# A change to a kernel

A Trainium2 kernel in raw Bass. Each change is traced through the code before it is run; then its result is given, and at the end why.

## The inputs

The reference program's inputs, by name, type and shape:

~~~text
x: float32 [1, 1024, 128]
ctx_1024: float32 [1, 6404, 128]
g_xattn: float32 [1]
g_ffn: float32 [1]
L0_xattn_Wq: float32 [128, 128]
L0_xattn_Wkv: float32 [16, 128]
L0_xattn_Wc: float32 [128, 128]
L0_ffn_rW1: float32 [128, 512]
L0_ffn_rb1: float32 [512]
L0_ffn_rW2: float32 [512, 512]
L0_ffn_rb2: float32 [512]
L0_ffn_rW3: float32 [512, 8]
L0_ffn_rb3: float32 [8]
L0_ffn_eW1: float32 [8, 128, 512]
L0_ffn_eb1: float32 [8, 512]
L0_ffn_eW2: float32 [8, 512, 128]
L0_ffn_eb2: float32 [8, 128]
~~~

## The kernel

This version passes the check below. Parts that the changes do not touch are left out, as marked.

~~~python
from contextlib import ExitStack
import concourse.bass as bass
from concourse import mybir
F32 = mybir.dt.float32
F32R = mybir.dt.float32r
BF16 = mybir.dt.bfloat16
U32 = mybir.dt.uint32
ALU = mybir.AluOpType
ACT = mybir.ActivationFunctionType
AX = mybir.AxisListType
P = 128
D = 128
TOK = 1024
NT = TOK // P
M = 6404
PAIRS = M // 2
NKV = -(-PAIRS // P)
TAIL = PAIRS - (NKV - 1) * P
H, DH = 16, 8
HALF = 512
NL = TOK // HALF
SCALE = 1.0 / (DH ** 0.5)
EPS = 1e-5
HID = 4 * D
KH = HID // P
E, TOPK = 8, 2
CAP = int(TOK / E * 1.25)
SLOTS = E * CAP
NS = SLOTS // P
NG, GH = 4, 4
RS = 32
W = 256
NQ = TOK // W
TQ = W // P
HB = HALF // W
NCH = 8
CH_ENDS = [2 * -(-PAIRS * (c + 1) // (2 * NCH)) for c in range(NCH)]
CHUNKS = [(0 if c == 0 else CH_ENDS[c - 1], CH_ENDS[c]) for c in range(NCH)]
CHUNK = max(e - b for b, e in CHUNKS)
MID = CHUNKS[NCH // 2][0]
NKG = -(-PAIRS // HALF)
LOWEST = -3.0e38
SEARCHED = NT - 2
STEP = CHUNKS[1][1] - CHUNKS[1][0]
LEAD = 5
FAR = 16384.0
def program(nc, x, ctx_mem, g_xattn, g_ffn, Wq, Wkv, Wc, rW1, rb1, rW2, rb2, rW3, rb3, eW1, eb1, eW2, eb2, out):
# ... lines 48 to 51 left out
    with ExitStack() as stack:
        def sb(name, shape, dt=F32):
            return stack.enter_context(nc.sbuf_tensor(name, shape, dt))
        def sem(name):
            return stack.enter_context(nc.semaphore(name))
        ps = stack.enter_context(nc.psum_tensor("ps", [P, 8 * HALF], F32))
        def bank(b, n=1):
            return ps[:, b * HALF:(b + n) * HALF]
# ... lines 60 to 63 left out
        consts = sb("consts", [P, HALF])
        C_WQ, C_WC, C_WKV, C_B, C_ROW = 0, 128, 256, 272, 320
# ... lines 66 to 86 left out
        def sba(name, shape, dt=F32):
            return attention.enter_context(nc.sbuf_tensor(name, shape, dt))
# ... lines 89 to 98 left out
        kd_blk = sba("kd_blk", [P, GH, HALF], F32R)
        q_rows = sba("q_rows", [P, NG, TOK], F32R)
        with ExitStack() as early:
            gain = early.enter_context(nc.sbuf_tensor("gain", [P, 3, CHUNK], F32))
            q_nat = early.enter_context(nc.sbuf_tensor("q_nat", [P, NT, D], F32))
            sel_hi = early.enter_context(nc.sbuf_tensor("sel_hi", [P, H, RS], F32R))
            sel_lo = early.enter_context(nc.sbuf_tensor("sel_lo", [P, H, RS], F32R))
            pick_p = early.enter_context(nc.sbuf_tensor("pick_p", [P, NT, P], BF16))
        k_blk = sba("k_blk", [P, GH, TOK], F32R)
# ... lines 108 to 118 left out
        at = sba("at", [P, 2], U32)
# ... lines 120 to 125 left out
        id_row = sba("id_row", [P, TOK])
# ... lines 127 to 148 left out
        weight_v = sba("weight_v", [P, NT])
        k_a = sba("k_a", [P, 2, P], F32R)
        rr = sba("rr", [P, 1])
        ge = sba("ge", [P, 8])
        k_low = sba("k_low", [P, 1])
        k_sgn = sba("k_sgn", [P, 1])
        k_one = sba("k_one", [P, 1])
        v_ext = sba("v_ext", [P, NT, RS])
        mx = sba("mx", [P, NT, H])
        nm_hi = shared[0:H, 0:TOK]
        nm_lo = shared[0:H, TOK:2 * TOK]
        kd_a = shared[:, 2 * TOK:2 * TOK + HALF]
        chosen = kd_blk[:].bitcast(F32)[:, 0:2, 0:CHUNK]
        m_rows = [nc.dram_tensor(f"m_rows{i}", [P * NCH, CHUNK], F32) for i in range(SEARCHED)]
        kv_flat = kv_nat[:].rearrange("p t two d -> p (t two d)")
        m_all = (kv_flat[:, 0:PAIRS], kv_flat[:, PAIRS:2 * PAIRS])
        probs = [s[:, 0:GH * W].rearrange("p (j l) -> p j l", j=GH)
                 for s in (kv_flat, kv_flat[:, GH * W:], kv_flat[:, 20 * W:], id_row)]
        av = kv_flat[:, 8 * W:16 * W].rearrange("p (a g l) -> p a g l", a=2, g=NG)
        mem = kv_flat[:, 16 * W:16 * W + TOK].rearrange("p (t d) -> p t d", t=NT)
        memT = kv_flat[:, 16 * W + TOK:16 * W + 2 * TOK]
        memT_d = kv_flat[:, 16 * W + 2 * TOK:16 * W + 2 * TOK + HALF]
        rise = kv_flat[:, 16 * W:16 * W + 4 * HALF].rearrange("p (b k) -> p b k", b=4)
        rden = sba("rden", [P, H])
        att = sba("att", [P, D])
        attT = sba("attT", [P, P])
        attention.close()
        routed = sb("routed", [P, NS, D])
        dT = sb("dT", [P, SLOTS])
        hh = sb("hh", [P, 2, KH, CAP])
        eoT = sb("eoT", [P, SLOTS])
        with ExitStack() as hidden:
            h1 = hidden.enter_context(nc.sbuf_tensor("h1", [P, KH, TOK], F32))
            h2 = hidden.enter_context(nc.sbuf_tensor("h2", [P, KH, TOK], F32))
        get = sb("get", [P, NS, TOK], F32R)
        r8 = sb("r8", [P, NT, E])
        m8 = sb("m8", [P, NT, 8])
# ... lines 186 to 220 left out
        xn_rows = nc.dram_tensor("xn_rows", [TOK, D], F32)
# ... lines 222 to 231 left out
        s_qhi = sem("q_hi_ready"); s_qlo = sem("q_lo_ready")
        s_kvT = sem("kv_transposed"); s_khi = sem("kvt_hi_ready"); s_klo = sem("kvt_lo_ready")
        s_sc = sem("scores_ready"); s_scd = sem("score_gains_product"); s_rl = sem("gains_ready"); s_qn = sem("q_nat_ready"); s_pair = [sem("pair0_gathered"), sem("pair1_gathered")]; s_kd = sem("pairs_differenced"); s_qnp = sem("q_nat_product"); s_dots = sem("pair_products_ready"); s_kz = sem("key_blocks_zeroed"); s_scu = sem("scores_used"); s_idx = sem("idx_ready")
        s_diag = sem("diag_ready"); s_row = sem("id_row_product"); s_rowc = sem("id_row_copied")
        s_q4 = sem("q_rows_product"); s_qa = sem("q_rows_ready"); s_cr = sem("best_chunk_ready"); s_mst = [sem(f"m_rows_stored{i}") for i in range(SEARCHED)]; s_ch = [sem("chunk0_gathered"), sem("chunk1_gathered")]; s_own = sem("own_row_ready"); s_at = sem("winning_pair_ready"); s_dot = sem("dot_ready"); s_hits = sem("hits_ready")
        s_first = sem("first_ready"); s_slot = sem("slots_product"); s_pk = sem("picks_ready")
        s_rows = sem("rows_product"); s_count = sem("row_count_ready"); s_idxc = sem("row_list_ready")
        s_mem = [sem(f"mem_gathered{j}") for j in range(4)]
        s_mT = sem("mem_transposed"); s_mTs = sem("memT_copied"); s_mkv = sem("mkv_product")
        s_ka = sem("keys_rounded"); s_kb = sem("mkv_ready"); s_md = sem("memT_differences"); s_kdp = sem("key_differences_product"); s_kda = sem("key_differences_rounded"); s_kdb = sem("key_difference_blocks"); s_p1d = sem("rises_product"); s_p1r = sem("rises_ready")
        s_p1 = sem("logits_for_max_ready"); s_p1u = sem("logits_for_max_used")
        s_nmrow = [sem(f"minus_max_row{L}") for L in range(NQ)]
        s_lg = sem("logits_ready"); s_ex = sem("probs_ready"); s_avd = sem("av_done"); s_avc = sem("av_copied")
        s_avT = sem("av_transposed"); s_att = sem("att_ready"); s_attT = sem("att_transposed"); s_attTs = sem("attT_copied")
        s_wc = sem("projected"); s_x1 = sem("x1_ready")
        s_dve = sem("dve_step"); s_dveb = sem("dve_attention_step"); s_pool = sem("pool_step")
        s_h1 = sem("h1_products"); s_h1s = sem("h1_ready"); s_h2 = sem("h2_products"); s_h2s = sem("h2_ready")
        s_rz = sem("router_columns_zeroed"); s_rp = sem("router_chunk_products"); s_rps = sem("router_chunks_copied"); s_fold = sem("fold_ready")
        s_r = sem("router_logits"); s_m8 = sem("router_sorted"); s_e8 = sem("router_exp")
# ... lines 251 to 259 left out
        KV_PIECE = 5
# ... lines 261 to 264 left out
        def item_of(e, k):
            return KH * e + k + turned_for[e].stop
        def item_of_turn(t):
            e = next(e for e in range(E) if t in turned_for[e])
            return KH * e + t
        combine_at = lambda i: ((0, 1, 2, 7)[i // 2] * HALF + (i % 2) * 2 * D)
        def turned_by(c):
            return 2 * -(-CHUNKS[c][1] // HALF)
        def turns_at(c):
            upto = [4, 6, 8, 10, 11, 13, 2 * NKG, 2 * NKG]
            return range(upto[c - 1], upto[c])
        def max_jobs(T):
            jobs, together = [], 2 if T <= 4 else 1
            for i in range(NT):
                h, mine = 0, []
                while h < H:
                    w = together if i < TQ or i == TQ and len(mine) <= LEAD else 1
                    mine.append((i, (h // GH, h % GH, h % GH + w)))
                    h += w
                if i:
                    mine.insert(1, (i - 1, None))
                jobs += mine
            return jobs + [(NT - 1, None)]
        def opening_of(T):
            return max_turns(T)[0] + LEAD
        def by_rise(T, m):
            return max_jobs(T)[m][1] is not None and m < opening_of(T)
        def places(T, m):
            return 4 if m < opening_of(T) else 3 if T <= 4 else 2
        def job_bank(T, m):
            return m % places(T, m) * (1 if m >= opening_of(T) and T <= 4 else 2)
        def logit_banks(T):
            return (3, 4, 5) if T <= 4 else (4, 5)
        def weighed_at(T, u):
            b = 3 if T == 3 else 2
            return range(u - b, u) if u and u % b == 0 and u <= NQ * NG * T else range(0)
        def rises_before(T, m):
            return sum(by_rise(T, k) for k in range(m))
        def max_turns(T):
            jobs = max_jobs(T)
            return [jobs.index((TQ * (q + 1) - 1, None)) + 1 for q in range(NQ)]
        def jobs_at(T, step):
            first, last = opening_of(T), (NQ - 1) * NG * T - 2
            def upto(x):
                return first + -(-(len(max_jobs(T)) - first) * min(x + 1, last) // last)
            return range(0 if step < 0 else upto(step - 1), upto(step))
        HIDDEN_AT = {0: [(1, 0)], 1: [(1, 1), (1, 2)], 2: [(1, 3)], 4: [(2, 0)], 6: [(2, 1)], 8: [(2, 2)]}
        def by_count(eng, emit):
            with eng.register("rows_" + str(eng.engine).split(".")[-1]) as reg:
                eng.wait_ge(s_count, 1)
                eng.reg_load(reg, n_rows[0:1, 0:1])
                n = eng.snap(reg, min_val=1, max_val=TOK)
                with eng.If(n <= 3 * P):
                    emit(3)
                with eng.Else():
                    with eng.If(n <= 4 * P):
                        emit(4)
                    with eng.Else():
                        emit(NT)
# ... lines 324 to 365 left out
        def _(pool):
            n = [0]
            def link(ins):
                n[0] += 1
                ins.then_inc(s_pool, 1)
                pool.wait_ge(s_pool, n[0])
# ... lines 372 to 417 left out
            def gather_chunk(i):
                b2 = i % 2
                pool.wait_ge(s_cr, i + 1)
                pool.wait_ge(s_mst[i], 16 * NCH)
                pool.indirect_dma_start(out=chosen[:, b2, :], out_offset=None, in_=m_rows[i][:, :],
                                        in_offset=bass.IndirectOffsetOnAxis(ap=chunk_row[:, b2:b2 + 1], axis=0)
                                        ).then_inc(s_ch[b2], 16)
            def gather_pair(i):
                b2 = i % 2
                pool.wait_ge(s_at, i + 1)
                pool.indirect_dma_start(out=pair[:, b2, :], out_offset=None, in_=kv_pairs,
                                        in_offset=bass.IndirectOffsetOnAxis(ap=at[:, b2:b2 + 1], axis=0)
                                        ).then_inc(s_pair[b2], 16)
            def products_of(i):
                b2 = i % 2
                pool.wait_ge(s_pair[b2], 16 * (i // 2 + 1))
                link(pool.tensor_tensor(pair[:, b2, D:], pair[:, b2, D:], pair[:, b2, 0:D], ALU.subtract))
                pool.wait_ge(s_qn, i // 4 + 1)
                pool.tensor_tensor(pair[:, b2, 0:D], pair[:, b2, D:], q_nat[:, i, :], ALU.mult).then_inc(s_dots, 1)
            def index_of(i):
                link(pool.tensor_copy(at_f[:], at[:, i % 2:i % 2 + 1]))
                pool.wait_ge(s_dot, i + 1)
                link(pool.tensor_scalar(odd[:], dot[:, i % 2:i % 2 + 1], 0.0, None, ALU.is_gt))
                link(pool.tensor_scalar(idxf[:, i:i + 1], at_f[:], 2.0, odd[:, 0:1], ALU.mult, ALU.add))
                if i:
                    pool.wait_ge(s_row, i)
                pool.tensor_scalar(diag[:], ident[:], idxf[:, i:i + 1], None, ALU.mult).then_inc(s_diag, 1)
            def own_row(i):
                pool.wait_ge(s_rowc, i + 1)
                if i:
                    pool.wait_ge(s_hits, i)
                pool.tensor_tensor(own[:], id_row[:, i * P:(i + 1) * P], not_earlier[:], ALU.add).then_inc(s_own, 1)
            def first_of(i):
                pool.wait_ge(s_hits, i + 1)
                link(pool.tensor_tensor(hits_a[:, i:i + 1], hits_a[:, i:i + 1], hits_b[:, i:i + 1], ALU.add))
                link(pool.tensor_scalar(first[:, i:i + 1], hits_a[:, i:i + 1], 0.0, None, ALU.is_equal))
                pool.tensor_tensor(seen_f[:, i + 1:i + 2], seen_f[:, i:i + 1], first[:, i:i + 1], ALU.add
                                   ).then_inc(s_first, 1)
                pool.wait_ge(s_first, i + 1)
# ... lines 457 to 468 left out
                else:
                    index_of(i - 1)
                if i >= 2:
                    first_of(i - 2)
                if i == NT - 1:
                    own_row(i - 1)
                if i >= SEARCHED:
                    gather_pair(i)
            first_of(NT - 2)
            pool.memset(kd_blk[:].bitcast(F32), 0.0)
            def gather(T):
                pool.wait_ge(s_idxc, 1)
                for t in range(T):
                    if t >= 4:
                        pool.wait_ge(s_mT, t - 3)
                    pool.indirect_dma_start(out=mem[:, t, :], out_offset=None, in_=kv,
                                            in_offset=bass.IndirectOffsetOnAxis(ap=row_u[:, t:t + 1], axis=0)
                                            ).then_inc(s_mem[t % 4], 16)
                    if t == 2:
                        pool.memset(k_blk[:].bitcast(F32)[:, :, 0:T * P], 0.0).then_inc(s_kz, 1)
            by_count(pool, gather)
            for half in range(NL):
                pool.wait_ge(s_ve, NL + half + 1)
                t = slice(4 * half, 4 * half + 4)
                pool.tensor_tensor(rstd[:, t], var_eps[:, t], minus_half[:, t], ALU.pow).then_inc(s_rstd, 1)
            pool.wait_ge(s_x1, NT)
            link(pool.iota(tok1_i8[:], pattern=[[P, NT]], base=1, channel_multiplier=1))
            link(pool.tensor_copy(tok1[:], tok1_i8[:]))
            for k in range(4):
# ... lines 498 to 514 left out
        def _(act):
# ... lines 516 to 525 left out
            act.wait_ge(s_cT, 1)
            act.copy(consts[:, 0:D], ps[:, 3 * HALF:3 * HALF + D]).then_inc(s_cs, 1)
            def round_kv(jobs):
                for k in jobs:
                    g, part = divmod(k, 2)
                    act.wait_ge(s_kvT, k + 1)
                    cols = slice(g * HALF, min((g + 1) * HALF, PAIRS))
                    act.copy(kvt_hi[part][:, cols], ps[:, (6 + part) * HALF:(6 + part) * HALF + cols.stop - cols.start]
                             ).then_inc(s_khi, 1)
            def copy_turned(half):
                act.wait_ge(s_xT, half + 1)
                act.copy(xnT[:, half * HALF:(half + 1) * HALF], bank(q_bank[half])).then_inc(s_xTs, 1)
            def round_q(half):
                act.wait_ge(s_qp, half + 1)
                act.copy(q_hi[:, half * HALF:(half + 1) * HALF], bank(q_bank[half])).then_inc(s_qhi, 1)
            def copy_q_nat(half):
                act.wait_ge(s_qnp, half + 1)
                act.copy(q_nat[:, 4 * half:4 * half + 4, :], bank(6).rearrange("p (t e) -> p t e", t=4)).then_inc(s_qn, 1)
            round_kv([0])
            copy_turned(0)
# ... lines 546 to 548 left out
            def index_row(i):
                act.wait_ge(s_row, i + 1)
                act.copy(id_row[:, i * P:(i + 1) * P], ps[:, 6 * HALF:6 * HALF + P]).then_inc(s_rowc, 1)
            def side_jobs(i):
                g, half = (i - 1) // NL, (i - 1) % NL
                act.wait_ge(s_q4, i)
                act.copy(q_rows[:, g, half * HALF:(half + 1) * HALF], bank(7)).then_inc(s_qa, 1)
            for i in range(NT):
                for c, (start, end) in enumerate(CHUNKS):
# ... lines 558 to 575 left out
                if i == 0:
                    copy_q_nat(0)
                    act.wait_ge(s_cT, 2)
                    act.copy(consts[:, D:C_ROW + 10], ps[:, 7 * HALF + D:7 * HALF + C_ROW + 10]).then_inc(s_cs, 1)
                    act.wait_ge(s_cs, 2)
                    act.activation(gates[:], consts[:, C_ROW + E:C_ROW + E + 2], ACT.Tanh).then_inc(s_cs, 1)
                    act.wait_ge(s_const, 5)
                    act.copy(wk_rep[:, :, 0:3 * DH].rearrange("p j (r d) -> p j r d", r=3),
# ... lines 584 to 586 left out
                    for r in (0, 2):
                        act.copy(sel_hi[:, :, r * DH:(r + 1) * DH], head_dims).then_inc(s_cs, 1)
                    act.copy(sel_lo[:, :, DH:2 * DH], head_dims).then_inc(s_cs, 1)
            side_jobs(NT)
            index_row(NT - 2)
            index_row(NT - 1)
            def hidden_rows(layer, half, k):
                src, done, to, c = ((s_h1, s_h1s, h1, C_B + E * KH) if layer == 1 else
                                    (s_h2, s_h2s, h2, C_B + E * KH + KH))
                n = KH * half + k
                act.wait_ge(src, n + 1)
                act.activation(to[:, k, half * HALF:(half + 1) * HALF], bank(n % 4), ACT.Relu,
                               bias=consts[:, c + k:c + k + 1]).then_inc(done, 1)
            def attention_act(T):
                for t in range(T + 1):
                    if t < T:
                        act.wait_ge(s_mT, t + 1)
                        act.copy(memT[:, t * P:(t + 1) * P], ps[:, (t % 2) * HALF:(t % 2) * HALF + P]).then_inc(s_mTs, 1)
                    if t:
                        act.wait_ge(s_mkv, t)
                        if t >= 3:
                            act.wait_ge(s_kb, t - 2)
                        b = 2 + (t - 1) % 2
                        act.activation(k_a[:, (t - 1) % 2, :], ps[:, b * HALF:b * HALF + P], ACT.Identity,
                                       scale=k_sgn[:, 0:1], bias=k_one[:, 0:1]).then_inc(s_ka, 1)
                act.wait_ge(s_kdp, 1)
                act.activation(kd_a[:, 0:T * P // 2], ps[:, 0:T * P // 2], ACT.Identity, scale=k_sgn[:, 0:1]
                               ).then_inc(s_kda, 1)
                steps, n = NG * T, 0
                def rise_of(m):
                    if by_rise(T, m):
                        act.wait_ge(s_p1d, rises_before(T, m) + 1)
                        w = (2 if T <= 4 else 1) * T * P // 2
                        b = (job_bank(T, m) + 1) * HALF
                        act.activation(rise[:, m % 4, 0:w], ps[:, b:b + w], ACT.Relu).then_inc(s_p1r, 1)
                for m in jobs_at(T, -1):
                    rise_of(m)
                def copy_av(group):
                    q, g = divmod(group, NG)
                    act.wait_ge(s_avd, (group + 1) * T)
                    if q >= 2:
                        act.wait_ge(s_avT, TQ * (q - 1))
                    act.copy(av[:, q % 2, g, :], ps[:, 6 * HALF:6 * HALF + W]).then_inc(s_avc, 1)
                for period in range(1, NQ + 2):
                    for s in range(steps):
                        if period == NQ + 1 and s - 1 in HIDDEN_AT and s != 3:
                            for layer, k in HIDDEN_AT[s - 1]:
                                hidden_rows(layer, 0, k)
                        if period >= 2 and s >= 3 and (s - 3) % 4 == 0 and (s - 3) // 4 < TQ:
                            act.wait_ge(s_attT, TQ * (period - 2) + (s - 3) // 4 + 1)
                            act.copy(attT[:], ps[:, 7 * HALF:7 * HALF + P]).then_inc(s_attTs, 1)
                        take = jobs_at(T, (period - 1) * steps + s) if period <= NQ else ()
                        if period <= NQ:
                            u = (period - 1) * steps + s
                            if u >= len(probs):
                                act.wait_ge(s_avd, u - len(probs) + 1)
                            for b in range(GH // HB):
                                act.wait_ge(s_lg, n + 1)
                                act.activation(probs[u % len(probs)][:, b * HB:(b + 1) * HB, :], bank(logit_banks(T)[n % len(logit_banks(T))]), ACT.Exp,
                                               scale=SCALE).then_inc(s_ex, 1)
                                n += 1
                                for m in (take[(len(take) + 1) // 2:] if b else take[:(len(take) + 1) // 2]):
                                    rise_of(m)
                        u = (period - 1) * steps + s
                        if u and s % T == 0 and u // T <= NQ * NG:
                            copy_av(u // T - 1)
                        if period == NQ + 1 and s == 0:
                            act.wait_ge(s_xT, NL + 1)
                            act.copy(xnT[:, 0:HALF], bank(4)).then_inc(s_xTs, 1)
                        if period == NQ + 1 and s == 3:
                            for layer, k in HIDDEN_AT[s - 1]:
                                hidden_rows(layer, 0, k)
            by_count(act, attention_act)
            hidden_rows(2, 0, 3)
            act.wait_ge(s_xT, NL + 2)
            act.copy(xnT[:, HALF:], bank(5)).then_inc(s_xTs, 1)
            for k in range(KH):
                hidden_rows(1, 1, k)
# ... lines 665 to 668 left out
            for e in range(E + 2):
                for t in (turned_for[e] if e < E else ()):
                    act.wait_ge(s_dT, t + 1)
                    b = (3 + item_of_turn(t) % 2) * HALF
                    act.copy(dT[:, t * P:(t + 1) * P], ps[:, b:b + P]).then_inc(s_dTs, 1)
                for k in (range(KH) if e < E else ()):
                    if k == 0 and e >= 2:
# ... lines 676 to 678 left out
                    act.activation(hh[:, e % 2, k, :], ps[:, b * HALF:b * HALF + CAP], ACT.Relu,
                                   bias=consts[:, C_B + KH * e + k:C_B + KH * e + k + 1]).then_inc(s_e1s, 1)
                if e >= 2 and e - 2 in groups:
                    act.wait_ge(s_iw, 1)
                    act.wait_ge(s_eT, groups.index(e - 2) + 1)
                    for n, t in enumerate(done_with[e - 2]):
                        act.activation(eo[:, t, 0, :], ps[:, 6 * HALF + n * P:6 * HALF + (n + 1) * P], ACT.Identity,
                                       scale=info[:, 1, t:t + 1]).then_inc(s_eh, 1)
        @block.vector
        def _(dve):
            n = [0]
            def link(ins):
                n[0] += 1
                ins.then_inc(s_dve, 1)
                dve.wait_ge(s_dve, n[0])
            def normalise(src, tiles, phase):
                dve.wait_ge(s_rstd, phase)
                for i in tiles:
                    dve.tensor_scalar(xn[:, i, :], src[:, i, :], mv[:, i, 0:1], rstd[:, i:i + 1],
                                      ALU.subtract, ALU.mult).then_inc(s_xn, 1)
# ... lines 699 to 712 left out
            def kvt_lows(jobs):
                for k in jobs:
                    g, part = divmod(k, 2)
                    dve.wait_ge(s_khi, k + 1)
                    cols = slice(g * HALF, min((g + 1) * HALF, PAIRS))
                    dve.tensor_tensor(kvt_lo[part][:, cols], ps[:, (6 + part) * HALF:(6 + part) * HALF + cols.stop - cols.start],
                                      kvt_hi[part][:, cols], ALU.subtract).then_inc(s_klo, 1)
            def low_q(half):
                dve.wait_ge(s_qhi, half + 1)
                cols = slice(half * HALF, (half + 1) * HALF)
                dve.tensor_tensor(q_lo[:, cols], bank(q_bank[half]), q_hi[:, cols], ALU.subtract).then_inc(s_qlo, 1)
# ... lines 724 to 726 left out
            def dot_of(i):
                dve.wait_ge(s_dots, i + 1)
                dve.tensor_reduce(dot[:, i % 2:i % 2 + 1], pair[:, i % 2, 0:D], AX.X, ALU.add).then_inc(s_dot, 1)
            def hits_of(i):
                if i:
                    dve.wait_ge(s_diag, i + 1)
                    dve.wait_ge(s_rowc, i)
                    dve.wait_ge(s_hits, i)
                    dve.tensor_scalar(junk[:, P:P + i * P], id_row[:, 0:i * P], idxf[:, i:i + 1], 0.0, ALU.is_equal,
                                      ALU.add, accum_out=hits_a[:, i:i + 1])
                dve.wait_ge(s_own, i + 1)
                dve.tensor_scalar(junk[:, 0:P], own[:], idxf[:, i:i + 1], 0.0, ALU.is_equal, ALU.add,
                                  accum_out=hits_b[:, i:i + 1]).then_inc(s_hits, 1)
            def best_of(i, c):
                if i < SEARCHED:
                    return best[:, i % 2, 0, c:c + 1]
                return best[:, i % 2, 1 + c // 4, c % 4:c % 4 + 1]
            def find_in_chunk(i):
                b2 = i % 2
                dve.wait_ge(s_ch[b2], 16 * (i // 2 + 1))
                link(dve.max_index(at8[:, b2, 0, :], best8[:, b2, 0, :], chosen[:, b2, :]))
                dve.scalar_tensor_tensor(out=at[:, b2:b2 + 1], in0=chunk8[:, b2, 0:1], scalar=float(STEP),
                                         in1=at8[:, b2, 0, 0:1], op0=ALU.mult, op1=ALU.add).then_inc(s_at, 1)
# ... lines 750 to 834 left out
            for i in range(NT):
                dve.tensor_scalar(pick_p[:, i, :], iota1[:], slot_p[:, i:i + 1], None, ALU.is_equal).then_inc(s_pk, 1)
            dve.wait_ge(s_rows, 1)
            link(dve.tensor_copy(row_c[:].rearrange("p k t -> p (k t)"), ps[:, 5 * HALF:5 * HALF + 3 * NT]))
            n[0] += 1
# ... lines 840 to 845 left out
            def attention_dve(T):
                n = [0]
                def link(ins):
                    n[0] += 1
                    ins.then_inc(s_dveb, 1)
                    dve.wait_ge(s_dveb, n[0])
                for t in range(T):
                    n[0] += 1
                    if t:
                        dve.wait_ge(s_dveb, n[0] - 1)
                    dve.tensor_scalar(junk[:], id_row[:], row_f[:, t:t + 1], 0.0, ALU.is_equal, ALU.add,
                                      accum_out=uses[:, t:t + 1]).then_inc(s_dveb, 1)
                dve.wait_ge(s_dveb, n[0])
                link(dve.tensor_tensor(weight_v[:, 0:T], uses[:, 0:T], row_c[:, 2, 0:T], ALU.mult))
                dve.wait_ge(s_kz, 1)
                hk = T * P // 2
                for t in range(T):
                    if t == T - 1:
                        dve.wait_ge(s_mTs, T)
                        dve.tensor_tensor(memT_d[:, 0:hk], memT[:, hk:2 * hk], memT[:, 0:hk], ALU.subtract
                                          ).then_inc(s_md, 1)
                    dve.wait_ge(s_ka, t + 1)
                    c, b, bv = slice(t * P, (t + 1) * P), (2 + t % 2) * HALF, (4 + t % 2) * HALF
                    for j in range(GH):
                        r = slice(RS * j, RS * (j + 1))
                        dve.scalar_tensor_tensor(out=k_blk[r, j, c], in0=ps[r, b:b + P], scalar=k_low[r, 0:1],
                                                 in1=k_a[r, t % 2, :].bitcast(F32), op0=ALU.mult, op1=ALU.add)
                    dve.tensor_copy(v_ext[:, t, DH:DH + 1], weight_v[:, t:t + 1])
                    dve.tensor_scalar(v_ext[:, t, 0:DH], ps[:, bv:bv + DH], weight_v[:, t:t + 1], None, ALU.mult
                                      ).then_inc(s_kb, 1)
                dve.wait_ge(s_kdp, 1)
                dve.wait_ge(s_kda, 1)
                for j in range(GH):
                    r = slice(RS * j, RS * (j + 1))
                    last = dve.scalar_tensor_tensor(out=kd_blk[r, j, 0:hk], in0=ps[r, 0:hk], scalar=k_low[r, 0:1],
                                                    in1=kd_a[r, 0:hk].bitcast(F32), op0=ALU.mult, op1=ALU.add)
                last.then_inc(s_kdb, 1)
                jobs, steps = max_jobs(T), NG * T
                hu = 2 if T <= 4 else 1
                def max_job(m):
                    i, unit = jobs[m]
                    dve.wait_ge(s_p1, m + 1)
                    if unit is not None and by_rise(T, m):
                        dve.wait_ge(s_p1r, rises_before(T, m) + 1)
                        g, j0, j1 = unit
                        for j in range(j0, j1):
                            b, k = job_bank(T, m) * HALF + (j - j0) * hk, slice((j - j0) * hk, (j - j0 + 1) * hk)
                            last = dve.tensor_tensor_reduce(out=rise[:, m % 4, k], in0=ps[:, b:b + hk],
                                                            in1=rise[:, m % 4, k], scale=1.0, scalar=LOWEST,
                                                            op0=ALU.add, op1=ALU.max,
# ... lines 896 to 997 left out
            dve.tensor_tensor(pick_a[:], iota1[:, 0:NS].unsqueeze(1).broadcast_to([P, kt, NS]),
                              slot_a[:].unsqueeze(2).broadcast_to([P, kt, NS]), ALU.is_equal).then_inc(s_dve, 1)
            link(dve.scalar_tensor_tensor(out=slot_b[:], in0=slot_a[:], scalar=-float(P), in1=slot1[:],
                                          op0=ALU.mult, op1=ALU.add))
# ... lines 1002 to 1044 left out
            def out_rows(c):
                t, b = slice(2 * c, 2 * c + 2), combine_at(2 * c)
                low = ps[:, b:b + HALF].rearrange("p (t k d) -> p t k d", t=2, k=2)[:, :, 1, :]
                dve.wait_ge(s_acc, c + 1)
                dve.tensor_tensor(fin[:, t, :], low, acc[:, t, :], ALU.add).then_inc(s_fin, 2)
# ... lines 1050 to 1058 left out
        def _(pe):
# ... lines 1060 to 1077 left out
            def turn_x(half):
                pe.wait_ge(s_xn, 4 * (half + 1))
                for t in range(4):
                    last = pe.transpose(ps[:, q_bank[half] * HALF + t * P:q_bank[half] * HALF + (t + 1) * P],
                                        xn[:, 4 * half + t, :], ident[:])
                last.then_inc(s_xT, 1)
            def project_q(half):
                pe.wait_ge(s_xTs, half + 1)
                pe.matmul(bank(q_bank[half]), consts[:, C_WQ:C_WQ + D], xnT[:, half * HALF:(half + 1) * HALF],
                          start=True, stop=True).then_inc(s_qp, 1)
            def project_q_nat(half):
                pe.wait_ge(s_qlo, half + 1)
                for t in range(4):
                    last = pe.matmul(ps[:, 6 * HALF + t * P:6 * HALF + (t + 1) * P],
                                     xnT[:, half * HALF + t * P:half * HALF + (t + 1) * P], consts[:, C_WQ:C_WQ + D],
                                     start=True, stop=True)
                last.then_inc(s_qnp, 1)
# ... lines 1095 to 1103 left out
            def small_operands():
                pe.wait_ge(s_const, 2)
                pe.wait_ge(s_small, 16 * 9)
                pe.wait_ge(s_klo, 2 * NKG)
                pe.transpose(ps[:, b7 + C_WC:b7 + C_WC + D], wc_nat[:], ident[:])
                pe.transpose(ps[:, b7 + C_WKV:b7 + C_WKV + 2 * DH], wkv_nat[:], ident[0:2 * DH, 0:2 * DH])
                nb = E * KH + 2 * KH + E
                pe.transpose(ps[:, b7 + C_B:b7 + C_B + nb], bias_nat[:], ident[0:nb, 0:nb])
                pe.matmul(ps[:, b7 + C_ROW:b7 + C_ROW + 10], ones[0:1, :], row10[:], start=True, stop=True
                          ).then_inc(s_cT, 1)
            def keep_clock(b, n, some):
                for _ in range(n):
                    pe.matmul(bank(b), some[:], some[:].unsqueeze(1).broadcast_to([P, 4, P]), start=True, stop=True)
            def index_row(i):
                pe.wait_ge(s_diag, i + 1)
                if i:
                    pe.wait_ge(s_rowc, i)
                else:
                    pe.wait_ge(s_qn, NL)
                pe.matmul(ps[:, 6 * HALF:6 * HALF + P], ones[:], diag[:], start=True, stop=True).then_inc(s_row, 1)
            def side_jobs(i):
                g, half = (i - 1) // NL, (i - 1) % NL
                heads, cols = slice(GH * g, GH * (g + 1)), slice(half * HALF, (half + 1) * HALF)
                pe.wait_ge(s_cs, 7)
                pe.wait_ge(s_qlo, half + 1)
                if i >= 2:
                    pe.wait_ge(s_qa, i - 1)
                pe.matmul(bank(7), sel_hi[:, heads, :].rearrange("p j r -> p (j r)"), q_hi[:, cols], start=True, stop=False)
                pe.matmul(bank(7), sel_lo[:, heads, :].rearrange("p j r -> p (j r)"), q_lo[:, cols], start=False, stop=True
                          ).then_inc(s_q4, 1)
            for i in range(NT):
                q_h, q_l = q_hi[:, i * P:(i + 1) * P], q_lo[:, i * P:(i + 1) * P]
                for c, (start, end) in enumerate(CHUNKS):
# ... lines 1137 to 1145 left out
                    for part, done in ((1, s_scd), (0, s_sc)):
# ... lines 1147 to 1150 left out
                        pe.matmul(o, q_h, lo, start=False, stop=False)
                        pe.matmul(o, q_l, hi, start=False, stop=True).then_inc(done, 1)
                    if c == 2 and i >= 1:
                        side_jobs(i)
# ... lines 1155 to 1177 left out
            pe.matmul(sl, below_b[:], first[:], start=True, stop=False)
            pe.matmul(sl, all_b[:], seen_f[:], start=False, stop=True).then_inc(s_slot, 1)
            keep_clock(3, 8, all_b)
            for i in range(NT):
                pe.wait_ge(s_pk, i + 1)
                last = pe.matmul(ps[:, 5 * HALF:5 * HALF + 3 * NT], pick_p[:, i, :],
                                 pick_t[:, i].rearrange("p k t -> p (k t)"), start=(i == 0), stop=(i == NT - 1))
            last.then_inc(s_rows, 1)
            keep_clock(3, 10, all_b)
            def hidden_products(layer, half, k):
# ... lines 1188 to 1200 left out
            def turn_xn(half):
                pe.wait_ge(s_xn, NT + 4 * (half + 1))
                for t in range(4):
                    last = pe.transpose(ps[:, (4 + half) * HALF + t * P:(4 + half) * HALF + (t + 1) * P],
                                        xn[:, 4 * half + t, :], ident[:])
                last.then_inc(s_xT, 1)
            def attention_pe(T):
                for t in range(T + 1):
                    if t < T:
                        pe.wait_ge(s_mem[t % 4], 16 * (t // 4 + 1))
                        if t >= 2:
                            pe.wait_ge(s_mTs, t - 1)
                        pe.transpose(ps[:, (t % 2) * HALF:(t % 2) * HALF + P], mem[:, t, :], ident[:]).then_inc(s_mT, 1)
                    if t:
                        k = t - 1
                        pe.wait_ge(s_mTs, t)
                        if k >= 2:
                            pe.wait_ge(s_kb, k - 1)
                        else:
                            pe.wait_ge(s_idxc, 1)
                        b, bv = (2 + k % 2) * HALF, (4 + k % 2) * HALF
                        pe.matmul(ps[:, b:b + P], wk_rep[:].rearrange("p j r -> p (j r)"), memT[:, k * P:(k + 1) * P],
                                  start=True, stop=True)
                        pe.matmul(ps[:, bv:bv + DH], memT[:, k * P:(k + 1) * P], consts[:, C_WKV + DH:C_WKV + 2 * DH],
                                  start=True, stop=True).then_inc(s_mkv, 1)
                        keep_clock(6, 2, all_b)
                hk = T * P // 2
                pe.wait_ge(s_md, 1)
                pe.matmul(ps[:, 0:hk], wk_rep[:].rearrange("p j r -> p (j r)"), memT_d[:, 0:hk], start=True, stop=True
                          ).then_inc(s_kdp, 1)
                keep_clock(6, 7, all_b)
                pe.wait_ge(s_kb, T)
                pe.wait_ge(s_kdb, 1)
                pe.wait_ge(s_qa, NT)
                jobs, steps, n = max_jobs(T), NG * T, 0
                hu = 2 if T <= 4 else 1
                def weigh(u):
                    group, t = divmod(u, T)
                    pe.wait_ge(s_ex, (GH // HB) * (u + 1))
                    if t == 0 and group:
                        pe.wait_ge(s_avc, group)
                    for j in range(GH):
                        last = pe.matmul(ps[RS * j:RS * (j + 1), 6 * HALF:6 * HALF + W], v_ext[:, t, :],
                                         probs[u % len(probs)][:, j, :], start=(t == 0), stop=(t == T - 1),
                                         skip_group_check=True)
                    last.then_inc(s_avd, 1)
                def max_job(m):
# ... lines 1248 to 1332 left out
            def router_chunks(half):
                pe.wait_ge(s_h2s, KH * (half + 1))
                for c in range(KH):
                    last = pe.matmul(ps[RS * c:RS * (c + 1), (4 + half) * HALF:(5 + half) * HALF], rw3_sb[:, c, :],
                                     h2[:, c, half * HALF:(half + 1) * HALF], start=True, stop=True,
                                     skip_group_check=True)
                last.then_inc(s_rp, 1)
            def router_logits(half):
                pe.wait_ge(s_fold, 1)
                for i in range(4 * half, 4 * half + 4):
                    if i % 2 == 0:
                        pe.wait_ge(s_rps, i // 2 + 1)
                    o = (6 + half) * HALF + (i % 4) * E
                    pe.matmul(ps[:, o:o + E], router_parts[:, i * P:(i + 1) * P], fold[:], start=True, stop=True
                              ).then_inc(s_r, 1)
# ... lines 1348 to 1359 left out
            pe.matmul(ps[:, 5 * HALF:5 * HALF + NT * E], ones[:],
                      counts[3][:, 3:3 + NT, :].rearrange("p t e -> p (t e)"), start=False, stop=True).then_inc(s_pos, 1)
            keep_clock(0, 11, iota1_b)
            for i in range(TOPK * NT):
# ... lines 1364 to 1369 left out
            def slot_free(item):
                if item >= 2:
                    before = item - 2
                    e = next(e for e in range(E) if before < KH * (e + 1) + turned_for[e].stop)
                    first = KH * e + turned_for[e].start
                    if before - first < len(turned_for[e]):
                        pe.wait_ge(s_dTs, turned_for[e].start + before - first + 1)
                    else:
                        pe.wait_ge(s_e1s, before - turned_for[e].stop + 1)
            def turn_routed(e):
                for t in turned_for[e]:
                    pe.wait_ge(s_rt[t], 16)
                    slot_free(item_of_turn(t))
                    b = (3 + item_of_turn(t) % 2) * HALF
                    pe.transpose(ps[:, b:b + P], routed[:, t, :], ident[:]).then_inc(s_dT, 1)
            turn_routed(0)
            rows_done = 0
            for e in range(E + 3):
# ... lines 1388 to 1393 left out
                for k in range(KH):
                    if e < E:
# ... lines 1396 to 1398 left out
                        pe.matmul(ps[:, b * HALF:b * HALF + CAP], ew1_sb[:, e, k * P:(k + 1) * P],
                                  dT[:, e * CAP:(e + 1) * CAP], start=True, stop=True).then_inc(s_e1, 1)
                    if 1 <= e <= E:
                        pe.wait_ge(s_e1s, KH * (e - 1) + k + 1)
# ... lines 1403 to 1431 left out
_INS = ['x', 'ctx_1024', 'g_xattn', 'g_ffn', 'L0_xattn_Wq', 'L0_xattn_Wkv', 'L0_xattn_Wc', 'L0_ffn_rW1', 'L0_ffn_rb1',
        'L0_ffn_rW2', 'L0_ffn_rb2', 'L0_ffn_rW3', 'L0_ffn_rb3', 'L0_ffn_eW1', 'L0_ffn_eb1', 'L0_ffn_eW2', 'L0_ffn_eb2']
def kernel(**inputs):
# ... lines 1435 to 1440 left out
    for name in _INS:
        a = _np.ascontiguousarray(inputs[name])
        arrays[f"in_{name}_dram"] = a
        args.append(nc.dram_tensor(f"in_{name}_dram", a.shape, _mybir.dt.from_np(a.dtype), kind="ExternalInput").ap())
    args.append(nc.dram_tensor("out_0_dram", (1, TOK, D), _mybir.dt.float32, kind="ExternalOutput").ap())
# ... lines 1446 to 1449 left out
~~~

## The check

Each version is built for the chip and then run in the instruction-level simulator with its race detector on. The run must end, and the outputs must be finite and agree with the reference within bounds. A version can fail by a data race, a semaphore race, a deadlock, NaN or inf, wrong values, a read of memory that it has not written, or a refusal by the build. The simulator fills memory that was never written with NaN and refuses most reads of bytes that still belong to an earlier tile. The race detector takes semaphore waits and drains, with what follows from them, as order. Queue order serves between TensorE's matmuls and transposes, except in the row-tile case below; on another engine it does not order a compute instruction's write after an earlier compute instruction's read, whatever the distance. It also counts as data races, when nothing orders them, two engines on one PSUM bank and 32-partition quadrant, reads included; two matmuls from different row tiles of one tiling mode into one bank and quadrant; and two Pool instructions in which different Q7 cores both read or both write the same 16 partitions, the cores being counted from each operand's start partition. A wait on an engine's compute instruction covers its earlier compute instructions. Most reads of SBUF or PSUM bytes last written under another tensor's name are refused, padding included.

## Change 1, to the kernel above

~~~diff
--- before.py
+++ after.py
@@ -167,6 +167,8 @@
         av = kv_flat[:, 8 * W:16 * W].rearrange("p (a g l) -> p a g l", a=2, g=NG)
         mem = kv_flat[:, 16 * W:16 * W + TOK].rearrange("p (t d) -> p t d", t=NT)
         memT = kv_flat[:, 16 * W + TOK:16 * W + 2 * TOK]
+        k_dense = kv_flat[:, 0:TOK]
+        kd_dense = kv_flat[:, TOK:TOK + HALF]
         memT_d = kv_flat[:, 16 * W + 2 * TOK:16 * W + 2 * TOK + HALF]
         rise = kv_flat[:, 16 * W:16 * W + 4 * HALF].rearrange("p (b k) -> p b k", b=4)
         rden = sba("rden", [P, H])
@@ -238,7 +240,7 @@
         s_rows = sem("rows_product"); s_count = sem("row_count_ready"); s_idxc = sem("row_list_ready")
         s_mem = [sem(f"mem_gathered{j}") for j in range(4)]
         s_mT = sem("mem_transposed"); s_mTs = sem("memT_copied"); s_mkv = sem("mkv_product")
-        s_ka = sem("keys_rounded"); s_kb = sem("mkv_ready"); s_md = sem("memT_differences"); s_kdp = sem("key_differences_product"); s_kda = sem("key_differences_rounded"); s_kdb = sem("key_difference_blocks"); s_p1d = sem("rises_product"); s_p1r = sem("rises_ready")
+        s_ka = sem("keys_rounded"); s_kb = sem("key_blocks01_ready"); s_kdn = sem("keys_dense"); s_kb_act = sem("key_block2_ready"); s_kb_pool = sem("key_block3_ready"); s_kdd = sem("key_differences_dense"); s_kdb_act = sem("key_difference_block2"); s_kdb_pool = sem("key_difference_block3"); s_vp = sem("values_product"); s_vx = sem("weighted_values_ready"); s_md = sem("memT_differences"); s_kdp = sem("key_differences_product"); s_kda = sem("key_differences_rounded"); s_kdb = sem("key_difference_blocks"); s_p1d = sem("rises_product"); s_p1r = sem("rises_ready")
         s_p1 = sem("logits_for_max_ready"); s_p1u = sem("logits_for_max_used")
         s_nmrow = [sem(f"minus_max_row{L}") for L in range(NQ)]
         s_lg = sem("logits_ready"); s_ex = sem("probs_ready"); s_avd = sem("av_done"); s_avc = sem("av_copied")
@@ -475,7 +477,7 @@
                 if i >= SEARCHED:
                     gather_pair(i)
             first_of(NT - 2)
-            pool.memset(kd_blk[:].bitcast(F32), 0.0)
+            link(pool.memset(kd_blk[:].bitcast(F32), 0.0))
             def gather(T):
                 pool.wait_ge(s_idxc, 1)
                 for t in range(T):
@@ -484,8 +486,18 @@
                     pool.indirect_dma_start(out=mem[:, t, :], out_offset=None, in_=kv,
                                             in_offset=bass.IndirectOffsetOnAxis(ap=row_u[:, t:t + 1], axis=0)
                                             ).then_inc(s_mem[t % 4], 16)
-                    if t == 2:
-                        pool.memset(k_blk[:].bitcast(F32)[:, :, 0:T * P], 0.0).then_inc(s_kz, 1)
+                r = slice(3 * RS, 4 * RS)
+                pool.wait_ge(s_kz, 1)
+                for j in range(min(T, 4)):
+                    pool.wait_ge(s_mem[j], 16 * -(-(T - j) // 4))
+                for t in range(T):
+                    c = slice(t * P, (t + 1) * P)
+                    pool.wait_ge(s_kdn, t + 1)
+                    pool.tensor_copy(k_blk[r, 3, c], k_dense[r, c]).then_inc(s_kb_pool, 1)
+                    pool.wait_ge(s_kb_pool, t + 1)
+                pool.wait_ge(s_kdd, 1)
+                pool.tensor_copy(kd_blk[r, 3, 0:T * P // 2], kd_dense[r, 0:T * P // 2]).then_inc(s_kdb_pool, 1)
+                pool.wait_ge(s_kdb_pool, 1)
             by_count(pool, gather)
             for half in range(NL):
                 pool.wait_ge(s_ve, NL + half + 1)
@@ -598,6 +610,15 @@
                 act.activation(to[:, k, half * HALF:(half + 1) * HALF], bank(n % 4), ACT.Relu,
                                bias=consts[:, c + k:c + k + 1]).then_inc(done, 1)
             def attention_act(T):
+                act.wait_ge(s_rows, 1)
+                act.activation(k_blk[:, :, 0:T * P], id_row[:, 0:T * P].unsqueeze(1).broadcast_to([P, GH, T * P]),
+                               ACT.Identity, scale=0.0).then_inc(s_kz, 1)
+                block2 = slice(2 * RS, 3 * RS)
+                def key_block(t):
+                    c = slice(t * P, (t + 1) * P)
+                    act.wait_ge(s_kdn, t + 1)
+                    act.copy(k_blk[block2, 2, c], k_dense[block2, c]).then_inc(s_kb_act, 1)
+                act.wait_ge(s_kz, 1)
                 for t in range(T + 1):
                     if t < T:
                         act.wait_ge(s_mT, t + 1)
@@ -605,13 +626,18 @@
                     if t:
                         act.wait_ge(s_mkv, t)
                         if t >= 3:
-                            act.wait_ge(s_kb, t - 2)
+                            act.wait_ge(s_kdn, t - 2)
                         b = 2 + (t - 1) % 2
                         act.activation(k_a[:, (t - 1) % 2, :], ps[:, b * HALF:b * HALF + P], ACT.Identity,
                                        scale=k_sgn[:, 0:1], bias=k_one[:, 0:1]).then_inc(s_ka, 1)
+                    if t >= 2:
+                        key_block(t - 2)
                 act.wait_ge(s_kdp, 1)
                 act.activation(kd_a[:, 0:T * P // 2], ps[:, 0:T * P // 2], ACT.Identity, scale=k_sgn[:, 0:1]
                                ).then_inc(s_kda, 1)
+                key_block(T - 1)
+                act.wait_ge(s_kdd, 1)
+                act.copy(kd_blk[block2, 2, 0:T * P // 2], kd_dense[block2, 0:T * P // 2]).then_inc(s_kdb_act, 1)
                 steps, n = NG * T, 0
                 def rise_of(m):
                     if by_rise(T, m):
@@ -865,20 +891,26 @@
                         dve.tensor_tensor(memT_d[:, 0:hk], memT[:, hk:2 * hk], memT[:, 0:hk], ALU.subtract
                                           ).then_inc(s_md, 1)
                     dve.wait_ge(s_ka, t + 1)
-                    c, b, bv = slice(t * P, (t + 1) * P), (2 + t % 2) * HALF, (4 + t % 2) * HALF
-                    for j in range(GH):
+                    c, b = slice(t * P, (t + 1) * P), (2 + t % 2) * HALF
+                    dve.scalar_tensor_tensor(out=k_dense[:, c], in0=ps[:, b:b + P], scalar=k_low[:, 0:1],
+                                             in1=k_a[:, t % 2, :].bitcast(F32), op0=ALU.mult, op1=ALU.add
+                                             ).then_inc(s_kdn, 1)
+                    dve.wait_ge(s_kdn, t + 1)
+                    for j in range(2):
                         r = slice(RS * j, RS * (j + 1))
-                        dve.scalar_tensor_tensor(out=k_blk[r, j, c], in0=ps[r, b:b + P], scalar=k_low[r, 0:1],
-                                                 in1=k_a[r, t % 2, :].bitcast(F32), op0=ALU.mult, op1=ALU.add)
-                    dve.tensor_copy(v_ext[:, t, DH:DH + 1], weight_v[:, t:t + 1])
-                    dve.tensor_scalar(v_ext[:, t, 0:DH], ps[:, bv:bv + DH], weight_v[:, t:t + 1], None, ALU.mult
-                                      ).then_inc(s_kb, 1)
-                dve.wait_ge(s_kdp, 1)
+                        last = dve.tensor_copy(k_blk[r, j, c], k_dense[r, c])
+                    last.then_inc(s_kb, 1)
+                dve.wait_ge(s_vp, 1)
+                dve.tensor_copy(v_ext[:, 0:T, DH], weight_v[:, 0:T])
+                dve.tensor_tensor(v_ext[:, 0:T, 0:DH], ps[:, 4 * HALF:4 * HALF + T * DH].rearrange("p (t d) -> p t d", t=T),
+                                  weight_v[:, 0:T].unsqueeze(2).broadcast_to([P, T, DH]), ALU.mult).then_inc(s_vx, 1)
                 dve.wait_ge(s_kda, 1)
-                for j in range(GH):
+                dve.scalar_tensor_tensor(out=kd_dense[:, 0:hk], in0=ps[:, 0:hk], scalar=k_low[:, 0:1],
+                                         in1=kd_a[:, 0:hk].bitcast(F32), op0=ALU.mult, op1=ALU.add).then_inc(s_kdd, 1)
+                dve.wait_ge(s_kdd, 1)
+                for j in range(2):
                     r = slice(RS * j, RS * (j + 1))
-                    last = dve.scalar_tensor_tensor(out=kd_blk[r, j, 0:hk], in0=ps[r, 0:hk], scalar=k_low[r, 0:1],
-                                                    in1=kd_a[r, 0:hk].bitcast(F32), op0=ALU.mult, op1=ALU.add)
+                    last = dve.tensor_copy(kd_blk[r, j, 0:hk], kd_dense[r, 0:hk])
                 last.then_inc(s_kdb, 1)
                 jobs, steps = max_jobs(T), NG * T
                 hu = 2 if T <= 4 else 1
@@ -1215,22 +1247,28 @@
                         k = t - 1
                         pe.wait_ge(s_mTs, t)
                         if k >= 2:
-                            pe.wait_ge(s_kb, k - 1)
+                            pe.wait_ge(s_kdn, k - 1)
                         else:
                             pe.wait_ge(s_idxc, 1)
-                        b, bv = (2 + k % 2) * HALF, (4 + k % 2) * HALF
+                        b = (2 + k % 2) * HALF
                         pe.matmul(ps[:, b:b + P], wk_rep[:].rearrange("p j r -> p (j r)"), memT[:, k * P:(k + 1) * P],
-                                  start=True, stop=True)
-                        pe.matmul(ps[:, bv:bv + DH], memT[:, k * P:(k + 1) * P], consts[:, C_WKV + DH:C_WKV + 2 * DH],
                                   start=True, stop=True).then_inc(s_mkv, 1)
                         keep_clock(6, 2, all_b)
+                for k in range(T):
+                    bv = 4 * HALF + k * DH
+                    last = pe.matmul(ps[:, bv:bv + DH], memT[:, k * P:(k + 1) * P], consts[:, C_WKV + DH:C_WKV + 2 * DH],
+                                     start=True, stop=True)
+                last.then_inc(s_vp, 1)
                 hk = T * P // 2
                 pe.wait_ge(s_md, 1)
                 pe.matmul(ps[:, 0:hk], wk_rep[:].rearrange("p j r -> p (j r)"), memT_d[:, 0:hk], start=True, stop=True
                           ).then_inc(s_kdp, 1)
                 keep_clock(6, 7, all_b)
-                pe.wait_ge(s_kb, T)
-                pe.wait_ge(s_kdb, 1)
+                for ready in (s_kb, s_kb_act, s_kb_pool):
+                    pe.wait_ge(ready, T)
+                for ready in (s_kdb, s_kdb_act, s_kdb_pool):
+                    pe.wait_ge(ready, 1)
+                pe.wait_ge(s_vx, 1)
                 pe.wait_ge(s_qa, NT)
                 jobs, steps, n = max_jobs(T), NG * T, 0
                 hu = 2 if T <= 4 else 1
~~~

### Trace

1. Hunks in diff order:
- Views `k_dense` (kv_flat columns 0:1024) and `kd_dense` (1024:1536).
- Eight new semaphores: `s_kdn`, `s_kb_act`, `s_kb_pool`, `s_kdd`, `s_kdb_act`, `s_kdb_pool`, `s_vp`, `s_vx`.
- Pool: the `kd_blk` memset becomes a `link`; the `k_blk` memset goes; block 3 copies (partitions 96:128) follow the gathers.
- ACT: zeroes `k_blk` from `id_row` with scale 0.0, copies block 2, and waits on `s_kdn` in place of `s_kb`.
- DVE: one full-width `k_dense`, blocks 0 and 1, one `v_ext` fill, one `kd_dense`; its `s_kdp` wait goes.
- PE: value products move after the loop into bank 4; waits change.

2. Views. kv_flat has 26*2*128 = 6656 columns. `mem` is 4096:5120, `memT` 5120:6144 and `memT_d` 6144:6656, so neither dense view meets them. They do meet `m_all[0]` (0:3202), `probs[0]` (0:1024) and `probs[1]` (1024:2048). The name stays kv_nat. Can an old reader of `m_all[0]` still be live? Stores of searched tiles are awaited by Pool, `pool.wait_ge(s_mst[i], 16 * NCH)`, and the searches lead through `s_at`, pair gather, dots and indices to the row list and `mem`, on which the first `s_ka` depends. Part of the search code is left out, but the printed dependence closes it.

3. Later overwriting: ACT writes `probs[0]` after `s_lg`. PE issues logits only after `for ready in (s_kb, s_kb_act, s_kb_pool)` at T and the three `s_kdb` waits at 1. Every reader of both dense views precedes those increments, so all three engines are finished.

4. Zeroing `k_blk`. It is allocated after `early` closes, so it covers those bytes: gain 4824 (CHUNK 402), q_nat 4096, sel_hi 2048, sel_lo 2048, pick_p 2048, 15064 of 16384 in all. Could ACT overwrite `pick_p` during the picks? PE's last read increments `s_rows`, and `act.wait_ge(s_rows, 1)` comes first. q_nat is read by `products_of`, whose `s_dots` leads to dots, indices and the picks; `sel_*` reads are earlier PE work. These close.

5. The source `id_row`: ACT wrote its eight blocks, and the last hit counts need block 7 before `first` reaches `s_slot` and the picks. Thus `s_rows` carries `s_rowc` 8 by dataflow, the final own-row lines being left out. The entries are finite indices up to 6403, so scale 0.0 gives zeros, not NaN. At T = 3 columns 0:384 of all four blocks are written; at T = 8, all 1024. ScalarE takes SBUF operands and computes scale times input, as the Trainium skill's ScalarE page states. The later `probs[3]` write into `id_row` follows `act.wait_ge(s_kz, 1)`.

6. Zero before data: DVE keeps `dve.wait_ge(s_kz, 1)` as context before `hk`; Pool has its own wait and ACT its own. The old `s_kz` also ordered the `kd_blk` memset before the block writes. What replaces that? `link` makes Pool wait for the memset before issuing any gather; gathers give `s_mem`, then `s_mT`, `s_mTs`, `s_mkv`, `s_ka`, `s_kdn`. All three `kd_blk` writers and PE lie downstream.

7. Pool cores. An operand starting at 96 is served by cores counted from there, so neighbouring full-width instructions matter. The Trainium skill's GPSIMD page says consecutive Pool instructions are no barrier between cores. Before: `link` finishes the memset and earlier compute, and `s_mem[j]` is awaited at 16*ceil((T-j)/4): 16 for T = 3 and 4, 32 for T = 8. Between copies: `pool.wait_ge(s_kb_pool, t + 1)`. After: `s_kdb_pool`. Each neighbour is separated. Operands are SBUF only. `link` counts at build time, so Pool's own later `s_pool` waits shift with it; no absolute outside wait on it is printed.

8. Loop, T = 3. ACT: t=0 memT; t=1 waits `s_mkv` 1, k_a slot 0, `s_ka` 1; t=2 `s_ka` 2, then `key_block(0)` needs `s_kdn` 1, which DVE gives after `s_ka` 1; t=3 waits `s_kdn` 1, refills slot 0, `s_ka` 3, `key_block(1)` needs `s_kdn` 2. DVE tile 2 first needs `s_mTs` 3, given at ACT t=2 before `key_block(0)`. PE tile k=2 waits `s_kdn` 1 before reusing bank 2. No cycle appears.

9. T = 8, middle t=5: ACT waits `s_kdn` 3 before refilling slot 0 last read by tile 2, then `key_block(3)` needs `s_kdn` 4, which needs `s_ka` 4, already given. Gather t=7 waits `s_mT` 4, which needs no Pool copy. Last: DVE tile 7 needs `s_mTs` 8 and `s_ka` 8, both given before ACT stops for `s_kdp`. PE's `s_kdp` follows `s_md`. ACT gives `s_kda` before `key_block(7)`, DVE gives `s_kdd`, and ACT finishes. No deadlock.

10. Key product banks. ACT reads bank 2 or 3, then `s_ka`; DVE reads it after, so the two readers never overlap. PE's reuse waits on `s_kdn`, which covers both. Removing DVE's `s_kdp` wait: ACT takes `s_kdp` before its read and gives `s_kda`, so PE's write and ACT's read of bank 0 both precede DVE.

11. Values. T products of 8 columns fill at most 64 columns of bank 4. Each starts its own group, and the Trainium skill's PSUM page says `first_mm` clears bits, not data, so earlier columns survive. Queue order holds on PE; all use 128 rows. DVE reads after `s_vp`. Early max jobs use banks 0, 2, 4, 6 with the next bank beside each; could one overwrite bank 4 too soon? `pe.wait_ge(s_vx, 1)` precedes them. `memT` is overwritten by `rise` only after `s_p1d`, also later.

12. `v_ext[:, 0:T, DH]` is [P, T], matching `weight_v[:, 0:T]`; the product is [P, T, 8] with one PSUM input. `weight_v` was linked. `s_vx` covers the copy before it.

13. Arithmetic: the same k_low*ps + k_a, held in F32 and then rounded once into F32R by the copy. Partitions and block indices match: 0, 1 DVE; 2 ACT; 3 Pool. Is Pool writing F32R refused? No printed rule forbids it, and the old memset's bitcast leaves a small doubt. Semaphores grow by eight against the 256 on the core, of which some are reserved; some declarations are left out.

14. Weighing: no race, cycle or missing producer was found. The riskiest new access is ACT's write of `k_blk` over `pick_p`, closed by `act.wait_ge(s_rows, 1)`; next are Pool's copies at partition 96, closed by the waits around each. The remaining doubt is a build refusal or an unseen line. Forecast: it should pass.

Verdict before the run: it passes the check (chance of passing: 85 in 100).

### Result

The version passed the check. It also gave the right result on a Trainium2 chip.

## Why change 1 passed

A near version failed with a data race:

~~~text
RaceCondition: Serialization hazard (Pool instruction with Q7 core 6 reading SBUF partitions 96-111 then Pool instruction with Q7 core 0 reading SBUF partitions 96-111): the earlier instruction completes at semaphore $163 >= 16 and engine Pool has only waited for $163 >= 0 when the current instruction issues; two Q7 cores both reading, or both writing, the same 16 SBUF partitions at the same time can corrupt data and hang the Pool engine (seen on trn2 hardware). Make the Pool engine wait for the earlier instruction's completion before it issues the current one.
Earlier instruction:
[cut]
~~~

From that version to this one:

~~~diff
--- before.py
+++ after.py
@@ -478,5 +478,5 @@
                     gather_pair(i)
             first_of(NT - 2)
-            pool.memset(kd_blk[:].bitcast(F32), 0.0)
+            link(pool.memset(kd_blk[:].bitcast(F32), 0.0))
             def gather(T):
                 pool.wait_ge(s_idxc, 1)
@@ -489,10 +489,14 @@
                 r = slice(3 * RS, 4 * RS)
                 pool.wait_ge(s_kz, 1)
+                for j in range(min(T, 4)):
+                    pool.wait_ge(s_mem[j], 16 * -(-(T - j) // 4))
                 for t in range(T):
                     c = slice(t * P, (t + 1) * P)
                     pool.wait_ge(s_kdn, t + 1)
                     pool.tensor_copy(k_blk[r, 3, c], k_dense[r, c]).then_inc(s_kb_pool, 1)
+                    pool.wait_ge(s_kb_pool, t + 1)
                 pool.wait_ge(s_kdd, 1)
                 pool.tensor_copy(kd_blk[r, 3, 0:T * P // 2], kd_dense[r, 0:T * P // 2]).then_inc(s_kdb_pool, 1)
+                pool.wait_ge(s_kdb_pool, 1)
             by_count(pool, gather)
             for half in range(NL):
~~~

Pool now runs compute copies whose operands start at partition 96, so Q7 core 0 serves 96-111. In a neighbour that starts at partition 0, core 6 serves them. The deciding rule is the check's and the message's: two cores must not both read, or both write, the same 16 partitions without a completion wait between. The GPSIMD skill page supports the premise: consecutive Pool instructions are no barrier between cores.

In the near version an earlier instruction in which core 6 reads 96-111, completing at 16, was still open when core 0 read them. The increment of 16 fits a DMA. The pair is likely a gather, reading `row_u[:, t:t + 1]`, and a later `pool.tensor_copy` reading `k_dense[r, c]`; the message is cut, and $163 is not named.

`s_kdn` 1 implies only the first two gathers, since PE awaits `s_mem[1]` before tile 0's `s_mkv`. The third has no such cover. Here `pool.wait_ge(s_mem[j], 16 * -(-(T - j) // 4))` finishes every gather: 16 each at T = 3 and 4, 32 each at T = 8.

Waits on `s_kb_pool` and `s_kdb_pool` separate the copies from what follows, and `link` closes the `kd_blk` memset. Dropping those alone: not run. In the starting kernel the Pool instructions printed around these lines start at partition 0.

The trace in hindsight. The forecast was right. Step 7 decided it: it took the cores as counted from the operand's start at 96, checked the neighbours before, between and after the copies, and recounted the `s_mem` waits correctly as 16, 16 and 32 for T = 3, 4 and 8. Step 6 closed the memset through `link`. Steps 2 and 5 leaned partly on left-out search and own-row lines, and said so; step 4 listed `gain` without tracing its readers. Step 13 left open a Pool write into F32R and the semaphore total; the build and the run settle both for this kernel.

To carry over. When Pool compute moves to operands that start at another partition, check that Pool has waited for the completion of each earlier Pool instruction touching those partitions, indirect gathers and their index reads included. A wait on a consumer's semaphore may cover only the first few gathers.
